# A change to a kernel

A Trainium2 kernel in Tile for eight cores. Each change is traced through the code before it is run; then its result is given, and at the end why.

## The inputs

From the reference program:

~~~python
kernel_name = 'mk_conv_attn_hybrid_d2_conv_nchw384_2a8d00'
~~~

The reference program's inputs, by name, type and shape, before any split over the cores:

~~~text
x: bfloat16 [8, 384, 32, 32]
L0_conv_qkv_w: bfloat16 [384, 1152]
L0_conv_qkv_b: bfloat16 [1152]
L0_conv_proj_w: bfloat16 [384, 384]
L0_conv_proj_b: bfloat16 [384]
L0_conv_mlp_w1: bfloat16 [2, 192]
L0_conv_mlp_b1: bfloat16 [192]
L0_conv_mlp_w2: bfloat16 [192, 8]
L0_conv_mlp_b2: bfloat16 [8]
L1_attn_qkv_w: bfloat16 [1152, 384]
L1_attn_proj_w: bfloat16 [384, 384]
L1_attn_proj_b: bfloat16 [384]
L1_ffn_W1: bfloat16 [1536, 384]
L1_ffn_b1: bfloat16 [1536]
L1_ffn_W2: bfloat16 [384, 1536]
L1_ffn_b2: bfloat16 [384]
~~~

## The kernel

This version passes the check below. Parts that the changes do not touch are left out, as marked.

~~~python
import math
from collections import deque
from contextlib import ExitStack
import numpy as np
import ml_dtypes
import concourse.bass as bass
import concourse.tile as tile
from concourse import mybir
from concourse.libnrt import PhysicalAddress
from concourse.replica_groups import get_dma_mask_from_physical, logical_to_physical_core_id
F32 = mybir.dt.float32
BF = mybir.dt.bfloat16
ALU = mybir.AluOpType
ACTF = mybir.ActivationFunctionType
AX = mybir.AxisListType
L = 128.0 - 1e-5
HOT = {(0, 1, 3), (1, 1, 2)}
BIG = 2.0**100
def input_shard_spec():
    return {"x": (("core_a", "core_b", "hbm"), None, None, None)}
def _consts():
    c = {}
    A = np.zeros((128, 3, 32), np.float32)
    AT = np.zeros((32, 3, 128), np.float32)
    for ch in range(384):
        A[ch % 128, ch // 128, ch // 12] = 1.0 / 12
        AT[ch // 12, ch // 128, ch % 128] = 1.0
    c["A"] = A.reshape(128, 96)
    c["AT"] = AT.reshape(32, 384)
    G1 = np.zeros((128, 12, 5), np.float32)
    for o in range(1535):
# ... lines 32 to 35 left out
    M = np.full((128, 2), BIG, np.float32)
    M[127, 0] = 0.0
# ... lines 38 to 43 left out
    for h in range(2):
        rows = slice(64 * h, 64 * h + 64)
        for t in range(4):
            i8[rows, t, 2 * t + h] = 1.0
            t8[2 * t + h, t, rows] = 1.0
    b = np.concatenate(
        [eye, eye - blk / 64.0, i8.reshape(128, 32), t8.reshape(128, 512), G1.reshape(128, 60), G2.reshape(128, 15)], 1
    )
    g = np.full((3, 63, 64), 31.0, np.float32)
    g[0] = np.arange(-31, 33)[None, :]
    g[1] = np.arange(-31, 32)[:, None]
    return c, b, g.reshape(3, 4032)
PE, ACT, DVE, POOL, SP = (
    mybir.EngineType.PE,
    mybir.EngineType.Activation,
    mybir.EngineType.DVE,
    mybir.EngineType.Pool,
    mybir.EngineType.SP,
)
OFF = dict(
    E=0, hid=32, xb=48, xg=54, xgr=150.25, grid=60, tabS=68, wqp=76.5, wq0=82.5, hold=32,
    w1n=132, wp1n=139, w1T=57.5, F1=48, F2=57, y1=66, t1b=66, tsq=72, xp=78,
    qT=90, kT=98, V0=106, O0=114, wp0n=122, OT0=126, t2=90, t2b=102, u=108, O1=114, tsq2=120,
    t1=132, V1=144, qk1=150.25, OT1=126, wp1T=162.25, AT=162.5, A=164, y2=132, res=144, rt2=150.25,
    f1n=6, f2n=15, ymx=26, ymn=27, gathA=30, gathB=0,
)
LIVE = {"t2", "rt2", "y1", "F2", "ymx", "ymn", "gathA", "gathB", "y2", "res"}
SAFE = dict(
    xb=0, wq0=6, wqp=13, xg=19, hid=28, grid=40, tabS=48, xgr=28, qT=34, kT=42, V0=50, E=102,
    w1n=134, wp1n=141, wp0n=143.5, A=146, AT=146.5, V1=156.25, sM=148, smb=162.375, sdg=25,
    w1T=6, wp1T=15.5, OT0=19, O0=102, t1=108, t1b=120, tsq=126, qk1=28, OT1=42, O1=48,
    t2b=102, tsq2=0, u=28, f1n=132, f2n=141, F1=6,
)
def kernel(tc: tile.TileContext, ins: dict, outs: list) -> None:
    nc = tc.nc
    out = outs[0]
    V, S, P, T = nc.vector, nc.scalar, nc.gpsimd, nc.tensor
    es = ExitStack()
    AR = es.enter_context(tc.tile_pool(name="arena", bufs=1))
    K = es.enter_context(tc.tile_pool(name="keep", bufs=1))
    W = es.enter_context(tc.tile_pool(name="work", bufs=2))
    PT = es.enter_context(tc.tile_pool(name="pt", bufs=8))
    dram = es.enter_context(tc.tile_pool(name="dram", bufs=1, space=bass.MemoryType.DRAM))
    psS = es.enter_context(tc.tile_pool(name="psS", bufs=2, space=bass.MemoryType.PSUM))
    psA = es.enter_context(tc.tile_pool(name="psA", bufs=2, space=bass.MemoryType.PSUM))
    psM = es.enter_context(tc.tile_pool(name="psM", bufs=2, space=bass.MemoryType.PSUM))
    cache, mode = {}, []
    def big(nm, shape, dt):
        key = nm if nm in LIVE or not mode else "safe_" + nm
        if key not in cache:
            cache[key] = AR.tile(shape, dt, name=key, offset=int((OFF if key == nm else SAFE)[nm] * 1024))
        return cache[key]
    def keep(shape, dt, name):
        if name not in cache:
            cache[name] = K.tile(shape, dt, name=name)
        return cache[name]
    def wf():
        return W.tile([128, 512], F32, name="wf", tag="wf", bufs=4)
    def wb():
        return W.tile([128, 512], BF, name="wb", tag="wb", bufs=8)
    def pm_():
        return psM.tile([128, 512], F32, name="pm")
    cf, cb, cg = _consts()
    def const(nm, arr, dt, eng):
        if dt == BF:
            arr = arr.astype(ml_dtypes.bfloat16)
        h = nc.inline_tensor(np.ascontiguousarray(arr))
        t = big(nm, list(arr.shape), dt) if nm in OFF else keep(list(arr.shape), dt, name="c_" + nm)
        eng.dma_start(out=t[:], in_=h[:, :])
        return t
    man = tc.manual_schedule(engines={PE, ACT, DVE, POOL})
    man.__enter__()
    rca = keep([128, 14, 8], F32, "rca")
    tbr = keep([128, 2], F32, "tbr")
    loaded = []
    def body(safe):
        w1m = keep([3, 192], BF, name="w1m")
        nc.sync.dma_start(out=w1m[0:2, :], in_=ins["L0_conv_mlp_w1"][:, :])
        grid = const("grid", cg, BF, nc.scalar)
        nc.sync.dma_start(out=w1m[2:3, :], in_=ins["L0_conv_mlp_b1"].rearrange("(o p) -> o p", o=1))
        S.preload_act_table_set("gelu_and_others")
        x = ins["x"].rearrange("o (t p) h w -> p (o t) (h w)", p=128)
        xb = big("xb", [128, 3, 1024], BF)
        nc.sync.dma_start(out=xb[:, 0, :], in_=x[:, 0, :])
        nc.sync.dma_start(out=xb[:, 1, :], in_=x[:, 1, :])
        nc.sync.dma_start(out=xb[:, 2, :], in_=x[:, 2, :])
        wq0 = big("wq0", [128, 3, 1152], BF)
        for ct in range(3):
            nc.sync.dma_start(out=wq0[:, ct, :], in_=ins["L0_conv_qkv_w"].rearrange("(t p) o -> p t o", p=128)[:, ct, :])
        cA = const("A", cf["A"], F32, nc.gpsimd)
        cAT = const("AT", cf["AT"], F32, nc.gpsimd)
        w2p = keep([128, 2, 32], BF, name="w2p")
        V.memset(w2p[:], 0.0)
        w2v = ins["L0_conv_mlp_w2"]
        nc.gpsimd.dma_start(out=w2p[:, 0, 0:8], in_=w2v[0:128, :])
        nc.gpsimd.dma_start(out=w2p[0:64, 1, 0:8], in_=w2v[128:192, :])
        nc.gpsimd.dma_start(out=w2p[64:128, 1, 0:8], in_=w2v[128:192, :])
        b2m = keep([128, 1], BF, name="b2m")
        V.memset(b2m[:], 0.0)
        for g in range(4):
            nc.gpsimd.dma_start(out=b2m[32 * g : 32 * g + 8, :], in_=ins["L0_conv_mlp_b2"].rearrange("(p o) -> p o", o=1))
        bq = keep([128, 8], BF, name="bq")
        V.memset(bq[:], 0.0)
        qkb = ins["L0_conv_qkv_b"]
        for h in range(2):
            nc.gpsimd.dma_start(
                out=bq[64 * h : 64 * h + 48, :], in_=qkb[0:768].rearrange("(j h d) -> d h j", h=2, d=48)[:, h, :]
            )
# ... lines 152 to 156 left out
        bv = keep([128, 3], BF, name="bv")
        w1n = big("w1n", [128, 9, 384], BF)
        nc.sync.dma_start(out=w1n[:], in_=ins["L1_attn_qkv_w"].rearrange("(t p) c -> p t c", p=128))
        wp0n = big("wp0n", [128, 3, 384], BF)
        nc.sync.dma_start(out=wp0n[:], in_=ins["L0_conv_proj_w"].rearrange("(t p) c -> p t c", p=128))
        nc.sync.dma_start(out=bv[:], in_=qkb[768:1152].rearrange("(t p) -> p t", p=128))
        bp0 = keep([128, 3], BF, name="bp0")
        nc.sync.dma_start(out=bp0[:], in_=ins["L0_conv_proj_b"].rearrange("(t p) -> p t", p=128))
        wp1n = big("wp1n", [128, 3, 384], BF)
        nc.sync.dma_start(out=wp1n[:], in_=ins["L1_attn_proj_w"].rearrange("(t p) c -> p t c", p=128))
        mhalf = keep([128, 4], F32, name="mhalf")
        P.memset(mhalf[:], -0.5)
        wqp = big("wqp", [128, 3, 8, 2, 64], BF)
        P.memset(wqp[:], 0.0)
        V1 = big("V1", [128, 8, 6, 65], BF)
        P.memset(V1[:, :, :, 64:65], 1.0)
        def warm(n):
            for _ in range(n):
                ps = pm_()
                T.matmul(ps[:], eye, cB[:, 288:800], start=True, stop=True)
        hid = big("hid", [128, 6 * 1008], BF)
        def hidden(k):
            ps = psS.tile([128, 2, 512], F32, name="ps")
            for q in range(2):
                if k < 4:
                    m0 = (2 * k + q) * 504
                    T.matmul(ps[:, q, 0:504], w1m[:, 0:128], grid[:, m0 : m0 + 504], start=True, stop=True)
                else:
                    for r in range(2):
                        m0 = r * 2016 + (2 * (k - 4) + q) * 504
                        T.matmul(
                            ps[64 * r : 64 * r + 64, q, 0:504], w1m[:, 128:192], grid[:, m0 : m0 + 504], start=True, stop=True
                        )
            S.activation(
                hid[:, k * 1008 : k * 1008 + 1008].rearrange("p (q n) -> p q n", q=2),
                ps[:, :, 0:504],
                ACTF.Gelu,
                scale=1.0 / 31.0,
            )
        w1rs = keep([128, 9], F32, name="w1rs")
        def rowsum(j):
            jk = wb()
            V.tensor_scalar(
                jk[:, 0:384], w1n[:, j, :], -1.0 / 384, None, op0=ALU.mult, op1=ALU.add, accum_out=w1rs[:, j : j + 1]
            )
        st = keep([128, 3, 2, 6], F32, name="st")
# ... lines 203 to 209 left out
        for k in range(5):
            hidden(k)
        pg = pm_()
        for ct in range(3):
            T.matmul(pg[0:32, 0:2], cA[:, ct * 32 : ct * 32 + 32], mv[:, ct, :], start=ct == 0, stop=False)
# ... lines 215 to 227 left out
        ps = psS.tile([128, 2, 512], F32, name="ps")
# ... lines 229 to 246 left out
        tab = cache.setdefault("tab", None) or dram.tile([8, 4032], BF, name="tab")
# ... lines 248 to 250 left out
        E = big("E", [128, 8, 2048], BF)
# ... lines 252 to 258 left out
        E4 = E[:].rearrange("p h (x u) -> p h x u", u=64)
# ... lines 260 to 273 left out
        def l0_qk(j, hf, eng="v"):
# ... lines 275 to 295 left out
        def l0_v(kt, eng="v"):
            ps = pm_()
            for ct in range(3):
                T.matmul(
                    ps[:, 0:384], xgr[:, ct, kt * 128 : kt * 128 + 128], wq0[:, ct, 768:1152], start=ct == 0, stop=ct == 2
                )
            src = ps[:, 0:384].rearrange("p (h d) -> p h d", d=48)
            if eng == "v":
                V.tensor_copy(V0[:, kt, :, 0:48], src)
            else:
                S.activation(V0[:, kt, :, 0:48], src, ACTF.Copy)
# ... lines 307 to 315 left out
        bp1f, fb1f, fb2f = vecf[:, 0:3], vecf[:, 3:15], vecf[:, 15:18]
# ... lines 317 to 319 left out
        onesf = keep([128, 128], F32, name="onesf")
        eyef = keep([128, 128], F32, name="eyef")
# ... lines 322 to 330 left out
        def late_x():
            pb = pm_()
            for ct in range(3):
                for k in range(3):
                    T.matmul(
                        pb[:, ct : ct + 1], wp0n[:, k, ct * 128 : ct * 128 + 128], bv[:, k : k + 1], start=k == 0, stop=k == 2
                    )
            V.tensor_tensor(bp0f[:], pb[:, 0:3], bp0[:], op=ALU.add)
        w1T = big("w1T", [128, 3, 1152], BF)
        wp1T = big("wp1T", [128, 3, 384], BF)
        def l1_weights():
            rs = w1rs
            for j0 in range(0, 9, 3):
                def red(j0=j0):
                    for j in range(j0, j0 + 3):
                        P.tensor_scalar(w1n[:, j, :], w1n[:, j, :], 1.0, rs[:, j : j + 1], op0=ALU.mult, op1=ALU.add)
                yield red
            for j0 in range(0, 9, 3):
                for ct in range(3):
                    def tr(j0=j0, ct=ct):
                        ps = pm_()
                        for j in range(j0, j0 + 3):
                            T.matmul(
                                ps[:, (j - j0) * 128 : (j - j0) * 128 + 128],
                                w1n[:, j, ct * 128 : ct * 128 + 128],
                                cen if j < 6 else eye,
                                start=True,
                                stop=True,
                            )
                        V.tensor_copy(w1T[:, ct, j0 * 128 : j0 * 128 + 384], ps[:, 0:384])
                    yield tr
            for ct in range(3):
                def trp(ct=ct):
                    ps = pm_()
                    for j in range(3):
                        T.matmul(
                            ps[:, j * 128 : j * 128 + 128], wp1n[:, j, ct * 128 : ct * 128 + 128], eye, start=True, stop=True
                        )
                    V.tensor_copy(wp1T[:, ct, :], ps[:, 0:384])
# ... lines 370 to 377 left out
        OT1 = big("OT1", [128, 2, 4, 384], BF)
        s0 = 48.0**-0.5
        class Block:
            def __init__(self, l, hf, p):
                self.l, self.hf, self.p = l, hf, p
                self.hs = slice(hf * 512, hf * 512 + 512)
                self.pt = {}
            def scores(self, kt, dst=None):
                k, q, o = (kT, qT, 0) if self.l == 0 else (qk1, qk1, 3)
                ps = psS.tile([128, 2, 512], F32, name="ps")
                for h in range(2):
                    r = slice(64 * h, 64 * h + 64)
                    T.matmul(
                        ps[:, h, :], k[r, o + self.p, kt * 128 : kt * 128 + 128], q[r, self.p, self.hs], start=True, stop=True
                    )
                pt = PT.tile([128, 2, 512], BF, name="pt", tag="pt", bufs=8) if dst is None else dst
                S.activation(pt[:], ps[:], ACTF.Exp, scale=s0 if self.l == 0 else 0.125)
                self.pt[kt] = pt
            def emult(self, kt, eng):
                off = 28 - 4 * kt
                pt = self.pt[kt][:].rearrange("p h (x y) -> p h x y", y=32)
                eng.tensor_tensor(
                    pt,
                    pt,
                    E4[:, 2 * self.p : 2 * self.p + 2, self.hf * 16 : self.hf * 16 + 16, off : off + 32],
                    op=ALU.mult,
                )
            def pv(self, kt, head=None):
                pt = self.pt[kt]
                if kt == 0 and head is None:
                    n = 1 if self.l == 0 else 2
                    self.acc = [psA.tile([128, 512], F32, name="acc") for r in range(n)]
                for h in range(2) if head is None else (head,):
                    for c in range(4):
                        if self.l == 0:
                            g = h * 4 + c
                            o, v = self.acc[0][:, g * 49 : g * 49 + 49], V0[:, kt, 2 * self.p + h, :]
                            first, last = g == 0, g == 7
                        else:
                            o, v = self.acc[h][:, c * 65 : c * 65 + 65], V1[:, kt, 2 * self.p + h, :]
                            first, last = c == 0, c == 3
                        T.matmul(
                            o, pt[:, h, c * 128 : c * 128 + 128], v, start=kt == 0 and first, stop=kt == 7 and last
                        )
            def exact(self):
                k, q, o = (kT, qT, 0) if self.l == 0 else (qk1, qk1, 3)
                n = 1 if self.l == 0 else 2
                self.acc = [psA.tile([128, 512], F32, name="acc") for r in range(n)]
                M, mb, dg = big("sM", [128, 512], F32), big("smb", [128, 512], F32), big("sdg", [128, 128], F32)
                def logits(kt, h):
                    ps = psS.tile([128, 2, 512], F32, name="ps")
                    r = slice(64 * h, 64 * h + 64)
                    T.matmul(
                        ps[:, 0, :],
                        k[r, o + self.p, kt * 128 : kt * 128 + 128],
                        q[r, self.p, self.hs],
                        start=True,
                        stop=True,
                    )
                    tq = wf()
                    if self.l == 0:
                        off = 28 - 4 * kt
                        V.scalar_tensor_tensor(
                            tq[:].rearrange("p (x y) -> p x y", y=32),
                            ps[:, 0, :].rearrange("p (x y) -> p x y", y=32),
                            s0,
                            E4[:, 2 * self.p + h, self.hf * 16 : self.hf * 16 + 16, off : off + 32],
                            op0=ALU.mult,
                            op1=ALU.add,
                        )
                    else:
                        V.tensor_scalar(tq[:], ps[:, 0, :], 0.125, None, op0=ALU.mult)
                    return tq
                for h in range(2):
                    for kt in range(8):
                        tq = logits(kt, h)
                        if kt == 0:
                            V.tensor_copy(M[:], tq[:])
                        else:
                            V.tensor_tensor(M[:], M[:], tq[:], op=ALU.max)
                    for c in range(4):
                        cs = slice(c * 128, c * 128 + 128)
                        ps = pm_()
                        T.transpose(ps[:, 0:128], M[:, cs], eyef[:])
                        mx = W.tile([128, 1], F32, name="mx")
                        V.tensor_reduce(mx[:], ps[:, 0:128], axis=AX.X, op=ALU.max)
                        V.tensor_scalar(dg[:], eyef[:], mx[:, 0:1], -1.0, op0=ALU.mult, op1=ALU.mult)
                        ps = pm_()
                        T.matmul(ps[:, 0:128], onesf[:], dg[:], start=True, stop=True)
                        V.tensor_copy(mb[:, cs], ps[:, 0:128])
                    for kt in range(8):
                        tq = logits(kt, h)
                        V.tensor_tensor(tq[:], tq[:], mb[:], op=ALU.add)
                        pt = PT.tile([128, 2, 512], BF, name="pt", tag="pt", bufs=8)
                        S.activation(pt[:, h, :], tq[:], ACTF.Exp)
                        self.pt[kt] = pt
                        self.pv(kt, h)
                self.finish()
            def finish(self):
                rc = rca[:, (0 if self.l == 0 else 8) + 4 * self.hf + self.p - self.l * self.hf, :]
                if self.l == 0:
                    a = self.acc[0][:, 0:392].rearrange("p (h c e) -> p h c e", h=2, e=49)
                    V.reciprocal(rc, a[:, :, :, 48])
                    V.tensor_tensor(
                        OT0[:, self.hf, :, self.p * 96 : self.p * 96 + 96].rearrange("p c (h d) -> p h c d", h=2),
                        a[:, :, :, 0:48],
                        rc.rearrange("p (h c) -> p h c", h=2).unsqueeze(3).to_broadcast([128, 2, 4, 48]),
                        op=ALU.mult,
                    )
                else:
                    for h in range(2):
                        a = self.acc[h][:, 0:260].rearrange("p (c e) -> p c e", e=65)
                        V.reciprocal(rc[:, 4 * h : 4 * h + 4], a[:, :, 64])
                        c0 = (2 * self.p + h) * 64
                        V.tensor_tensor(
                            OT1[:, self.hf, :, c0 : c0 + 64],
                            a[:, :, 0:64],
                            rc[:, 4 * h : 4 * h + 4].unsqueeze(2).to_broadcast([128, 4, 64]),
                            op=ALU.mult,
                        )
        def flip(l, hf, ct, eng="v"):
            OT, O = (OT0, O0) if l == 0 else (OT1, O1)
            ps = pm_()
            for c in range(4):
                T.matmul(
                    ps[:, c * 128 : c * 128 + 128], OT[:, hf, c, ct * 128 : ct * 128 + 128], eye, start=True, stop=True
                )
            if eng == "v":
                V.tensor_copy(O[:, ct, hf * 512 : hf * 512 + 512], ps[:])
            else:
                S.activation(O[:, ct, hf * 512 : hf * 512 + 512], ps[:], ACTF.Copy)
        chain, quick, back = deque(), deque(), []
        def drive(steps, pvs, post, rate):
            n, done, i, mul, last = len(steps), 0, 0, 0, 0
            when = {}
            while i < n or done < len(pvs) or chain or quick:
                if i < n:
                    b, kt, dst = steps[i]
# ... lines 516 to 518 left out
                for _ in range(2):
                    if done < len(pvs):
                        b, kt, lag = pvs[done]
                        if (id(b), kt) in when and when[id(b), kt] + lag <= i:
                            b.pv(kt)
                            done += 1
                            if kt == 7:
                                b.finish()
                                key = (b.l, b.hf, b.p)
                                for q, (gap, f) in enumerate(post.get(key, [])):
                                    if len(post[key]) == 1:
                                        quick.append((i + 2, f))
                                    else:
                                        chain.append((i + (0 if key in HOT else 2) if q == 0 else 0, gap, f))
                                if key == (1, 1, 2):
                                    late = [t for t in chain if t[2] in ffn_first]
                                    rest = [(0, t[1], t[2]) for t in chain if t[2] not in ffn_first]
                                    chain.clear()
                                    chain.extend(rest[:5] + [(0, 0, t[2]) for t in late] + rest[5:])
                busy = False
                while quick and quick[0][0] <= i:
                    quick.popleft()[1]()
                    busy = True
                for _ in range(rate(i)):
                    if chain and chain[0][0] <= i and last + chain[0][1] <= i:
                        chain.popleft()[2]()
                        last = i
                        busy = True
                live = [t for t in back if t[0] <= i]
                need = 0
                for j, t in enumerate(live):
                    need = max(need, -(-(j + 1) // max(1, t[1] - i)))
                if i < n and not busy and need == 0:
                    warm(1)
                for t in live[:need]:
                    t[2]()
                    back.remove(t)
                for _ in range(2):
                    if mul < i and mul < n and steps[mul][0].l == 0 and i >= 5:
                        b, kt, _ = steps[mul]
                        b.emult(kt, P if mul % 4 == 1 and (mul < 16 or 48 < mul < 58) else V)
                        when[id(b), kt] = i
                        mul += 1
                i += 1
        def l0_proj(hf, ct):
            hs = slice(hf * 512, hf * 512 + 512)
            ps = pm_()
            for k in range(3):
                T.matmul(ps[:], wp0n[:, k, ct * 128 : ct * 128 + 128], O0[:, k, hs], start=k == 0, stop=k == 2)
# ... lines 568 to 576 left out
        def l1_qk(hf, js, fast):
# ... lines 578 to 581 left out
                def mm(j=j):
                    ps = pm_()
                    for ct in range(3):
                        T.matmul(ps[:], w1T[:, ct, j * 128 : j * 128 + 128], t1b[:, ct, hs], start=ct == 0, stop=ct == 2)
                    raw, sq = wb(), wb()
                    V.tensor_copy(raw[:], ps[:])
                    if fast:
                        S.activation(sq[:], ps[:], ACTF.Square)
                    else:
                        V.tensor_tensor(sq[:], raw[:], raw[:], op=ALU.mult)
                    raws.append(raw)
                    sqs.append(sq)
                yield mm
            rt = []
            def nrm():
                r = W.tile([8, 512], BF, name="r8", bufs=2)
                rt.append(r)
                ps = pm_()
                for i in range(n):
                    T.matmul(ps[0 : 2 * n, :], i8[:, i, 0 : 2 * n], sqs[i][:], start=i == 0, stop=i == n - 1)
                ln = W.tile([8, 512], F32, name="ln8", bufs=1)
                S.activation(ln[0 : 2 * n, :], ps[0 : 2 * n, :], ACTF.Ln)
                S.activation(r[0 : 2 * n, :], ln[0 : 2 * n, :], ACTF.Exp, bias=cb63[0 : 2 * n, 0:1], scale=-0.5)
            yield nrm
            for i, j in enumerate(js):
                def ap(i=i, j=j):
                    bc = pm_()
                    T.matmul(bc[:], t8[0 : 2 * n, i, :], rt[0][0 : 2 * n, :], start=True, stop=True)
                    V.tensor_tensor(qk1[:, j, hs], raws[i][:], bc[:], op=ALU.mult)
                yield ap
        def l1_v(hf):
            rt = []
            def stats():
                r1 = W.tile([128, 4], F32, name="r1", bufs=2)
# ... lines 616 to 624 left out
                mm = W.tile([128, 4, 2], F32, name="mm")
                V.tensor_scalar(mm[:], ps[:, 0:8].rearrange("p (k q) -> p k q", q=2), 1.0 / 384, None, op0=ALU.mult)
                vr = W.tile([128, 4], F32, name="vr")
# ... lines 628 to 653 left out
        def mk(f, *a):
            return lambda: f(*a)
# ... lines 656 to 659 left out
        def l1_proj(hf, ct):
            hs = slice(hf * 512, hf * 512 + 512)
            ps = pm_()
            for p in range(3):
                T.matmul(ps[:], wp1T[:, p, ct * 128 : ct * 128 + 128], O1[:, p, hs], start=p == 0, stop=p == 2)
            V.scalar_tensor_tensor(t2[:, ct, hs], ps[:], bp1f[:, ct : ct + 1], t1[:, ct, hs], op0=ALU.add, op1=ALU.add)
            if hf == 0:
                P.tensor_copy(t2b[:, ct, hs], t2[:, ct, hs])
                V.tensor_tensor(tsq2[:, ct, hs], t2b[:, ct, hs], t2b[:, ct, hs], op=ALU.mult)
            else:
                S.activation(t2b[:, ct, hs], t2[:, ct, hs], ACTF.Copy)
                S.activation(tsq2[:, ct, hs], t2[:, ct, hs], ACTF.Square)
        def ln2(hf):
# ... lines 673 to 696 left out
            for ct in range(3):
                def b(ct=ct):
                    mn, rr = st2
                    df = wf()
                    (P if hf == 0 or ct == 2 else V).tensor_tensor(df[:], t2[:, ct, hs], mn[:], op=ALU.subtract)
                    V.tensor_tensor(u[:, ct, hs], df[:], rr[:], op=ALU.mult)
                yield b
        F1 = big("F1", [128, 3, 1536], BF)
        F2 = big("F2", [128, 12, 384], BF)
        def ffn_weights():
# ... lines 707 to 709 left out
            nc.sync.dma_start(out=f2n[:], in_=ins["L1_ffn_W2"].rearrange("(t p) c -> p t c", p=128))
            for (wn, nt, nf, G, mask, dst, cnt, nm) in (
                (f1n, 12, 384, G1, cM[:, 0:1], F1, 307 * 384, "1"),
                (f2n, 3, 1536, G2, cM[:, 1:2], F2, 76 * 1536, "2"),
            ):
                gm = keep([128, 5], F32, name="gm" + nm)
                mt = keep([128, nt], F32, name="mt" + nm)
                def mean(wn=wn, gm=gm, mt=mt, nt=nt, nf=nf, G=G):
                    ps = pm_()
                    pieces = [(k, f) for k in range(nt) for f in range(0, nf, 128)]
                    for i, (k, f) in enumerate(pieces):
                        T.matmul(
                            ps[:, 0:5],
                            wn[:, k, f : f + 128],
                            G[:, 5 * k : 5 * k + 5],
                            start=i == 0,
                            stop=i == len(pieces) - 1,
                        )
                    V.tensor_copy(gm[:], ps[:, 0:5])
                def bcast(gm=gm, mt=mt, nt=nt, G=G, cnt=cnt):
                    ps = pm_()
                    T.matmul(ps[:, 0:5], onesf[:], gm[:], start=True, stop=True)
                    gb = W.tile([128, 5], F32, name="gb")
                    V.tensor_scalar(gb[:], ps[:, 0:5], -BIG / cnt, None, op0=ALU.mult)
                    sel = W.tile([128, 60], F32, name="sel")
# ... lines 735 to 739 left out
                    )
                    V.tensor_reduce(mt[:], sel[:, 0 : 5 * nt].rearrange("p (k g) -> p k g", g=5), axis=AX.X, op=ALU.add)
                yield mean
                yield bcast
                step = max(1, nt // 4)
                for k0 in range(0, nt, step):
                    def dif(k0=k0, step=step, wn=wn, mt=mt, nt=nt, mask=mask):
                        for k in range(k0, k0 + step):
                            P.tensor_scalar(
                                wn[:, k, :],
                                wn[:, k, :],
                                mask if k == nt - 1 else BIG,
                                mt[:, k : k + 1],
                                op0=ALU.mult,
                                op1=ALU.add,
                            )
                    yield dif
                for k0 in range(0, nt, 4):
                    kn = min(4, nt - k0)
                    for c in range(nf // 128):
                        def tr(c=c, k0=k0, kn=kn, wn=wn, dst=dst):
                            ps = pm_()
                            for k in range(kn):
                                T.matmul(
                                    ps[:, k * 128 : k * 128 + 128],
                                    wn[:, k0 + k, c * 128 : c * 128 + 128],
                                    eye,
                                    start=True,
                                    stop=True,
                                )
                            V.tensor_scalar(
                                dst[:, c, k0 * 128 : (k0 + kn) * 128],
                                ps[:, 0 : kn * 128],
                                1.0,
                                -1.0,
                                op0=ALU.min,
                                op1=ALU.max,
                            )
                        yield tr
        y1 = big("y1", [128, 12, 1024], BF)
        y1m = keep([128, 26], F32, name="y1m")
        P.memset(y1m[:], 0.0)
        ymx = big("ymx", [128, 512], BF)
        ymn = big("ymn", [128, 512], BF)
        def ymset():
            P.memset(ymx[:], 0.0)
            P.memset(ymn[:], 0.0)
        def ffn1(hf, o):
            hs = slice(hf * 512, hf * 512 + 512)
            ps = pm_()
            for ct in range(3):
                T.matmul(ps[:], F1[:, ct, o * 128 : o * 128 + 128], u[:, ct, hs], start=ct == 0, stop=ct == 2)
            if hf == 0 or o % 4 == 3:
                V.tensor_scalar(
                    y1[:, o, hs],
                    ps[:],
                    fb1f[:, o : o + 1],
                    None,
                    op0=ALU.add,
                    op1=ALU.max,
                    accum_out=y1m[:, 12 * hf + o : 12 * hf + o + 1],
                )
            else:
                S.activation(y1[:, o, hs], ps[:], ACTF.Identity, bias=fb1f[:, o : o + 1])
                V.tensor_tensor(ymx[:], ymx[:], y1[:, o, hs], op=ALU.max)
            V.tensor_tensor(ymn[:], ymn[:], y1[:, o, hs], op=ALU.min)
        back.append((0, 3, mk(l0_qk, 4, 1, "s")))
        for kt in range(8):
            back.append((0, kt // 2 + 6, mk(l0_v, kt, "v" if kt % 4 == 3 else "s")))
        for p in range(1, 4):
            for j, hf in ((p, 0), (p + 4, 0), (p + 4, 1), (p, 1)):
                back.append((0, 8 * p + (4 if (j, hf) == (p + 4, 1) else 0), mk(l0_qk, j, hf, "s" if p == 1 else "v")))
        back.append((0, 33, late_x))
        for j in range(9):
            rowsum(j)
        if not safe:
            V.tensor_reduce(tbr[:, 0:1], tabS[:], axis=AX.X, op=ALU.max)
            V.tensor_reduce(tbr[:, 1:2], tabS[:], axis=AX.X, op=ALU.min)
        for f in l1_weights():
            back.append((6, 36, f))
        back.sort(key=lambda t: t[1])
        b0 = {(hf, p): Block(0, hf, p) for hf in range(2) for p in range(4)}
        b1 = {(hf, p): Block(1, hf, p) for hf in range(2) for p in range(3)}
        hold = None if safe else big("hold", [128, 8, 2, 512], BF)
        steps = [(b0[hf, p], kt, None) for hf in range(2) for p in range(4) for kt in range(8)]
        for p in range(3):
            for kt in range(4):
                steps.append((b1[0, p], kt, None if p == 0 or safe else hold[:, 4 * p - 4 + kt, :, :]))
        steps += [(b1[0, p], kt, None) for p in range(3) for kt in range(4, 8)]
        steps += [(b1[1, p], kt, None) for p in range(3) for kt in range(8)]
        pvs = [(b0[hf, p], kt, 1 if (hf, p) == (1, 3) and kt > 3 else 3 if (hf, p) != (0, 0) else 1) for hf in range(2) for p in range(4) for kt in range(8)]
        pvs += [(b1[hf, p], kt, 4 if kt < 2 else 2) for hf in range(2) for p in range(3) for kt in range(8)]
        def fl(l, hf, ct, eng="v"):
            return (1, mk(flip, l, hf, ct, eng))
        pj = {hf: [mk(l0_proj, hf, ct) for ct in range(3)] for hf in range(2)}
        a03, a14, a25 = (list(l1_qk(0, js, False)) for js in ([0, 3], [1, 4], [2, 5]))
        v0, v1 = list(l1_v(0)), list(l1_v(1))
        k1 = list(l1_qk(1, [3, 4, 5], True))
        pr = {hf: [mk(l1_proj, hf, ct) for ct in range(3)] for hf in range(2)}
        ln = {hf: list(ln2(hf)) for hf in range(2)}
        rt2 = big("rt2", [128, 3, 1024], BF)
        def early(ct):
            S.activation(
                rt2[:, ct, :].rearrange("p (y x) -> p x y", x=32), t2[:, ct, :].rearrange("p (x y) -> p x y", y=32), ACTF.Copy
            )
        flag = keep([1, 1], mybir.dt.int32, "flag")
        def vet():
            bad = keep([128, 6], F32, "bad")
            flat = rca[:].rearrange("p a b -> p (a b)")
            V.tensor_reduce(bad[:, 0:1], flat, axis=AX.X, op=ALU.max)
            V.tensor_reduce(bad[:, 1:2], flat, axis=AX.X, op=ALU.min)
            V.tensor_scalar(bad[:, 2:3], bad[:, 0:1], 1e20, None, op0=ALU.is_gt)
            V.scalar_tensor_tensor(bad[:, 3:4], bad[:, 1:2], 1e-30, bad[:, 2:3], op0=ALU.is_lt, op1=ALU.add)
            V.scalar_tensor_tensor(bad[:, 4:5], tbr[:, 0:1], 4e8, bad[:, 3:4], op0=ALU.is_gt, op1=ALU.add)
            V.scalar_tensor_tensor(bad[:, 5:6], tbr[:, 1:2], 2.5e-9, bad[:, 4:5], op0=ALU.is_lt, op1=ALU.add)
            ps = pm_()
            T.matmul(ps[0:1, 0:1], onesf[:, 0:1], bad[:, 5:6], start=True, stop=True)
            V.tensor_copy(flag[:], ps[0:1, 0:1])
        def load():
            loaded.append(nc.values_load(flag[0:1, 0:1], min_val=0, max_val=768))
# ... lines 860 to 882 left out
        def serial():
# ... lines 884 to 896 left out
                    b0[hf, p].exact()
            for hf in range(2):
                for ct in range(3):
                    flip(0, hf, ct)
                for ct in range(3):
                    l0_proj(hf, ct)
            for hf in range(2):
                for js in ([0, 3], [1, 4], [2, 5]):
                    for f in l1_qk(hf, js, False):
                        f()
                for f in l1_v(hf):
                    f()
            for hf in range(2):
                for p in range(3):
                    b1[hf, p].exact()
            ymset()
            for f in ffn_weights():
                f()
            for hf in range(2):
                for ct in range(3):
                    flip(1, hf, ct)
                for ct in range(3):
                    l1_proj(hf, ct)
                for f in ln2(hf):
                    f()
                for o in range(12):
                    ffn1(hf, o)
            for ct in range(3):
                early(ct)
        if safe:
            serial()
            return None
        q1 = list(l1_qk(1, [0, 1, 2], False))
        for k, f in enumerate(q1):
            back.append((76 + k if k < 3 else 81 if k == 3 else 80 + k, 87, f))
        back.append((74, 80, ymset))
        fw = list(ffn_weights())
        w1f, w2f = fw[: 2 + 4 + 9], fw[2 + 4 + 9 :]
        for k, f in enumerate(w1f):
            back.append((76 + 2 * k if k < 2 else 79 if k < 6 else 82 + k, 77 + 2 * k if k < 2 else 80 if k < 6 else 99, f))
        for k, f in enumerate(w2f):
            back.append((80 + 2 * k if k < 2 else 86 if k < 5 else 96, 81 + 2 * k if k < 2 else 87 if k < 5 else 111, f))
        back.sort(key=lambda t: t[1])
        drive(steps, pvs, post, lambda i: 2 if 60 <= i < 112 else 1 if i < 60 else 40)
        return t2, rt2, y1, y1m, ymx, ymn, F2, b2r, ones, onesf, eyef, warm, flag
    t2, rt2, y1, y1m, ymx, ymn, F2, b2r, ones, onesf, eyef, warm, flag = body(False)
    (unsafe,) = loaded
    with tc.If(unsafe < 1, preferred_fallthrough_block=False) as safe_so_far:
        pass
    with safe_so_far.Else():
        mode.append(True)
        body(True)
    ov = out.rearrange("b (t p) h w -> t p b (h w)", p=128)
    gathA = big("gathA", [128, 3, 3, 1024], BF)
    gathB = big("gathB", [128, 3, 4, 1024], BF)
    def gather(cc, sems, gath, src, own, ranks):
        n = len(ranks)
        for arm in tc.SwitchCoreId([POOL, SP]):
            rank = arm.logical % 8
# ... lines 956 to 985 left out
    gather(cc, cc.sems[0:3], gathA, rt2, False, (5, 6, 7))
    def gamma(mx, n, nm):
        g1 = keep([128, 1], F32, name=nm + "1")
        V.tensor_reduce(g1[:], mx[:, 0:n], axis=AX.X, op=ALU.max)
        ps = pm_()
        T.transpose(ps[0:1, 0:128], g1[:], eyef[:])
        g2 = keep([1, 4], F32, name=nm + "2")
        V.tensor_reduce(g2[:, 0:1], ps[0:1, 0:128], axis=AX.X, op=ALU.max)
        V.tensor_scalar(g2[:, 1:2], g2[:, 0:1], 1e-5, 1.0 / 128.0, op0=ALU.add, op1=ALU.mult)
        V.reciprocal(g2[:, 0:1], g2[:, 1:2])
        V.tensor_scalar(g2[:, 2:3], g2[:, 1:2], -L, None, op0=ALU.mult)
        V.tensor_scalar(g2[:, 1:2], g2[:, 1:2], L, None, op0=ALU.mult)
        ps = pm_()
        T.matmul(ps[:, 0:3], onesf[0:1, :], g2[:, 0:3], start=True, stop=True)
        g = keep([128, 3], F32, name=nm)
        V.tensor_copy(g[:], ps[:, 0:3])
        return g
    V.tensor_reduce(y1m[:, 24:25], ymx[:], axis=AX.X, op=ALU.max)
    V.tensor_reduce(y1m[:, 25:26], ymn[:], axis=AX.X, op=ALU.max, apply_absolute_value=True)
    y2p = {}
    for ct in range(2):
        tt = psS.tile([128, 2, 512], F32, name="ps")
        for hf in range(2):
            y2p[ct, hf] = tt[:, hf, :]
    for hf in range(2):
        y2p[2, hf] = psA.tile([128, 512], F32, name="acc")[:]
    for ct in range(3):
        for hf in range(2):
            T.matmul(y2p[ct, hf], b2r[:, ct * 128 : ct * 128 + 128], ones[0:1, 0:1].to_broadcast([1, 512]), start=True, stop=False)
    g1 = gamma(y1m, 26, "ga")
    warm(14)
    for o in range(12):
        V.tensor_scalar(y1[:, o, :], y1[:, o, :], g1[:, 1:2], g1[:, 2:3], op0=ALU.min, op1=ALU.max)
        S.activation(y1[:, o, :], y1[:, o, :], ACTF.Gelu, scale=g1[:, 0:1])
        for ct in range(3):
# ... lines 1021 to 1031 left out
        for hf in range(2):
# ... lines 1033 to 1038 left out
        for hf in range(2):
# ... lines 1040 to 1054 left out
~~~

## The check

Each version is built for the chip and then run in the instruction-level simulator with its race detector on. The run must end, and the outputs must be finite and agree with the reference within bounds. A version can fail by a data race, a semaphore race, a deadlock, NaN or inf, wrong values, a read of memory that it has not written, or a refusal by the build. The simulator fills memory that was never written with NaN and refuses most reads of bytes that still belong to an earlier tile. Tile gives a tile its slot at its first write; tiles of one tag take their slots in the order in which the code first writes them, while other ready work may be reordered; a deadlock over slots is found when the kernel is built. The race detector takes semaphore waits and drains, with what follows from them, as order. Queue order serves between TensorE's matmuls and transposes, except in the row-tile case below; on another engine it does not order a compute instruction's write after an earlier compute instruction's read, whatever the distance. It also counts as data races, when nothing orders them, two engines on one PSUM bank and 32-partition quadrant, reads included; two matmuls from different row tiles of one tiling mode into one bank and quadrant; and two Pool instructions in which different Q7 cores both read or both write the same 16 partitions, the cores being counted from each operand's start partition. A wait on an engine's compute instruction covers its earlier compute instructions. Most reads of SBUF or PSUM bytes last written under another tensor's name are refused, padding included.

## Change 1, to the kernel above

~~~diff
--- before.py
+++ after.py
@@ -70,10 +70,34 @@
 LIVE = {"t2", "rt2", "y1", "F2", "ymx", "ymn", "gathA", "gathB", "y2", "res"}
 SAFE = dict(
     xb=0, wq0=6, wqp=13, xg=19, hid=28, grid=40, tabS=48, xgr=28, qT=34, kT=42, V0=50, E=102,
-    w1n=134, wp1n=141, wp0n=143.5, A=146, AT=146.5, V1=156.25, sM=148, smb=162.375, sdg=25,
+    w1n=134, wp1n=141, wp0n=143.5, A=146, AT=146.5, V1=156.25, sL=66, sM=148, smb=162.375, sdg=25,
     w1T=6, wp1T=15.5, OT0=19, O0=102, t1=108, t1b=120, tsq=126, qk1=28, OT1=42, O1=48,
     t2b=102, tsq2=0, u=28, f1n=132, f2n=141, F1=6,
 )
+class Aside:
+    def __init__(self, nc, scratch):
+        self.nc, self.scratch = nc, scratch
+    def _sbuf(self, x):
+        if not isinstance(x, bass.AP) or x.tensor.space != bass.MemoryType.PSUM:
+            return x
+        t = self._view(x)
+        self.nc.scalar.activation(t, x, ACTF.Copy)
+        return t
+    def _view(self, x):
+        t = self.scratch()[0 : x.shape[0], 0 : math.prod(x.shape[1:])]
+        return t.rearrange("p (a b) -> p a b", b=x.shape[2]) if len(x.shape) == 3 else t
+    def scalar_tensor_tensor(self, out, in0, scalar, in1, op0, op1):
+        t = self._view(in0)
+        self.tensor_scalar(t, in0, scalar, None, op0=op0)
+        self.tensor_tensor(out, t, in1, op=op1)
+    def __getattr__(self, op):
+        if op in ("bn_stats", "bn_aggr", "tensor_reduce", "reciprocal"):
+            return getattr(self.nc.vector, op)
+        def run(out, *a, **k):
+            if "accum_out" in k:
+                return getattr(self.nc.vector, op)(out, *a, **k)
+            return getattr(self.nc.gpsimd, op)(out, *(self._sbuf(x) for x in a), **k)
+        return run
 def kernel(tc: tile.TileContext, ins: dict, outs: list) -> None:
     nc = tc.nc
     out = outs[0]
@@ -117,6 +141,7 @@
     tbr = keep([128, 2], F32, "tbr")
     loaded = []
     def body(safe):
+        V = Aside(nc, wf) if safe else nc.vector
         w1m = keep([3, 192], BF, name="w1m")
         nc.sync.dma_start(out=w1m[0:2, :], in_=ins["L0_conv_mlp_w1"][:, :])
         grid = const("grid", cg, BF, nc.scalar)
@@ -423,53 +448,45 @@
                 k, q, o = (kT, qT, 0) if self.l == 0 else (qk1, qk1, 3)
                 n = 1 if self.l == 0 else 2
                 self.acc = [psA.tile([128, 512], F32, name="acc") for r in range(n)]
-                M, mb, dg = big("sM", [128, 512], F32), big("smb", [128, 512], F32), big("sdg", [128, 128], F32)
-                def logits(kt, h):
-                    ps = psS.tile([128, 2, 512], F32, name="ps")
+                lg, M, mb, dg = (big(nm, [128, w], F32) for nm, w in (("sL", 4096), ("sM", 512), ("smb", 512), ("sdg", 128)))
+                for h in range(2):
                     r = slice(64 * h, 64 * h + 64)
-                    T.matmul(
-                        ps[:, 0, :],
-                        k[r, o + self.p, kt * 128 : kt * 128 + 128],
-                        q[r, self.p, self.hs],
-                        start=True,
-                        stop=True,
-                    )
-                    tq = wf()
-                    if self.l == 0:
-                        off = 28 - 4 * kt
-                        V.scalar_tensor_tensor(
-                            tq[:].rearrange("p (x y) -> p x y", y=32),
-                            ps[:, 0, :].rearrange("p (x y) -> p x y", y=32),
-                            s0,
-                            E4[:, 2 * self.p + h, self.hf * 16 : self.hf * 16 + 16, off : off + 32],
-                            op0=ALU.mult,
-                            op1=ALU.add,
+                    for kt in range(8):
+                        ps = psS.tile([128, 2, 512], F32, name="ps")
+                        T.matmul(
+                            ps[:, 0, :],
+                            k[r, o + self.p, kt * 128 : kt * 128 + 128],
+                            q[r, self.p, self.hs],
+                            start=True,
+                            stop=True,
                         )
-                    else:
-                        V.tensor_scalar(tq[:], ps[:, 0, :], 0.125, None, op0=ALU.mult)
-                    return tq
-                for h in range(2):
+                        tq = lg[:, kt * 512 : kt * 512 + 512]
+                        S.activation(tq, ps[:, 0, :], ACTF.Copy, scale=s0 if self.l == 0 else 0.125)
+                        if self.l == 0:
+                            off = 28 - 4 * kt
+                            tv = tq.rearrange("p (x y) -> p x y", y=32)
+                            P.tensor_tensor(
+                                tv,
+                                tv,
+                                E4[:, 2 * self.p + h, self.hf * 16 : self.hf * 16 + 16, off : off + 32],
+                                op=ALU.add,
+                            )
+                    nc.vector.tensor_reduce(M[:], lg[:].rearrange("p (k q) -> p q k", q=512), axis=AX.X, op=ALU.max)
+                    ps = pm_()
+                    for c in range(4):
+                        T.transpose(ps[:, c * 128 : c * 128 + 128], M[:, c * 128 : c * 128 + 128], eyef[:])
+                    mx = W.tile([128, 4], F32, name="mx")
+                    nc.vector.tensor_reduce(mx[:], ps[:].rearrange("p (c q) -> p c q", q=128), axis=AX.X, op=ALU.max)
+                    ps = pm_()
+                    for c in range(4):
+                        P.tensor_scalar(dg[:], eyef[:], mx[:, c : c + 1], -1.0, op0=ALU.mult, op1=ALU.mult)
+                        T.matmul(ps[:, c * 128 : c * 128 + 128], onesf[:], dg[:], start=True, stop=True)
+                    S.activation(mb[:], ps[:], ACTF.Copy)
                     for kt in range(8):
-                        tq = logits(kt, h)
-                        if kt == 0:
-                            V.tensor_copy(M[:], tq[:])
-                        else:
-                            V.tensor_tensor(M[:], M[:], tq[:], op=ALU.max)
-                    for c in range(4):
-                        cs = slice(c * 128, c * 128 + 128)
-                        ps = pm_()
-                        T.transpose(ps[:, 0:128], M[:, cs], eyef[:])
-                        mx = W.tile([128, 1], F32, name="mx")
-                        V.tensor_reduce(mx[:], ps[:, 0:128], axis=AX.X, op=ALU.max)
-                        V.tensor_scalar(dg[:], eyef[:], mx[:, 0:1], -1.0, op0=ALU.mult, op1=ALU.mult)
-                        ps = pm_()
-                        T.matmul(ps[:, 0:128], onesf[:], dg[:], start=True, stop=True)
-                        V.tensor_copy(mb[:, cs], ps[:, 0:128])
-                    for kt in range(8):
-                        tq = logits(kt, h)
-                        V.tensor_tensor(tq[:], tq[:], mb[:], op=ALU.add)
+                        tq = lg[:, kt * 512 : kt * 512 + 512]
+                        P.tensor_tensor(tq, tq, mb[:], op=ALU.add)
                         pt = PT.tile([128, 2, 512], BF, name="pt", tag="pt", bufs=8)
-                        S.activation(pt[:, h, :], tq[:], ACTF.Exp)
+                        S.activation(pt[:, h, :], tq, ACTF.Exp)
                         self.pt[kt] = pt
                         self.pv(kt, h)
                 self.finish()
@@ -789,6 +806,9 @@
             ps = pm_()
             for ct in range(3):
                 T.matmul(ps[:], F1[:, ct, o * 128 : o * 128 + 128], u[:, ct, hs], start=ct == 0, stop=ct == 2)
+            if safe:
+                S.activation(y1[:, o, hs], ps[:], ACTF.Identity, bias=fb1f[:, o : o + 1])
+                return
             if hf == 0 or o % 4 == 3:
                 V.tensor_scalar(
                     y1[:, o, hs],
@@ -921,6 +941,13 @@
                     f()
                 for o in range(12):
                     ffn1(hf, o)
+            nc.vector.tensor_reduce(
+                y1m[:, 0:1],
+                y1[:].rearrange("p o n -> p (o n)"),
+                axis=AX.X,
+                op=ALU.max,
+                apply_absolute_value=True,
+            )
             for ct in range(3):
                 early(ct)
         if safe:
~~~

### Trace

1. Hunks in order.
 - `SAFE` gains `sL=66`, an arena offset in KiB.
 - Class `Aside` is added. It routes vector-style calls to `nc.gpsimd`, copies PSUM inputs through ScalarE into a scratch tile, and keeps four ops plus anything with `accum_out` on `nc.vector`.
 - `body` rebinds `V` to `Aside(nc, wf)` when `safe`; tag `wf` has 4 slots of [128, 512] F32.
 - `exact` now writes eight logit blocks into `lg`, which is `sL`, [128, 4096] F32. It reduces them with one strided reduce, packs four transposes into one `pm`, and packs four `onesf` matmuls into another.
 - `ffn1` in the safe branch writes `y1` by one ScalarE Identity and returns.
 - `serial` gains an absolute-max reduce of `y1` into `y1m[:, 0:1]`, before its `early` calls.

2. `Aside` operands. Is PSUM kept away from Pool? `run` maps every positional input through `_sbuf`, and a PSUM `x` is replaced by `t` after `self.nc.scalar.activation(t, x, ACTF.Copy)`. The printed calls pass tensors positionally and ops by keyword, for example `V.tensor_tensor(qk1[:, j, hs], raws[i][:], bc[:], op=ALU.mult)`. There `bc` becomes a [128, 512] scratch. `V.tensor_scalar(dst..., ps[:, 0 : kn * 128], 1.0, -1.0, ...)` needs at most 512 columns, which fits. No printed safe call through `V` writes PSUM.

3. Rank of the view. `_view` restores three dimensions only. In `finish` for layer 0 the input `a[:, :, :, 0:48]` is [128, 2, 4, 48], so `t` is a flat [128, 384]. The copy then has a 4-D source and a 2-D destination of equal count, in order (h, c, d). The following Pool `tensor_tensor` has a 4-D output, the flat `t`, and a 4-D broadcast `rc`. Does equal count suffice? The passing `V.reciprocal(rc, a[:, :, :, 48])` has [128, 8] against [128, 2, 4], which shows that the builder accepts equal counts for that op. For `tensor_tensor` no printed line settles it. Element order would be right if accepted, since the flat order equals the order of the other two. This stays a modest risk of refusal.

4. `scalar_tensor_tensor` in `l1_proj`: `t` is one `wf`, and the copy of `ps` is a second. The Pool `tensor_scalar` adds `bp1f[:, ct : ct + 1]`, then `tensor_tensor` adds `t1`. The result equals `(ps + bp1) + t1`. Two live scratch tiles fit in 4 slots. In the `ln2` tail, `df` is one more, and `mn`, `rr` come from left-out lines, as do some of the calls in `l0_qk`, `l0_proj`, `l1_v` and `serial`; these are not judged.

5. `exact`, h = 0. At kt = 0 `tq = lg[:, 0:512]`, at kt = 3 it is 1536:2048, at kt = 7 it is 3584:4096, so all 4096 columns are written before the reduce. The scale is `s0` or 0.125 as before, and E is added in place by Pool. The view `"p (k q) -> p q k"` gives 512 outputs over 8 keys, matching `M`. The [128, 4] `mx` receives the maximum of each transposed 128-column piece.

6. Packed matmuls. Four transposes share one bank in disjoint columns, and then four `start=True` matmuls share that of another `pm` tile. Does a later start flag damage an earlier piece? The Trainium skill's PSUM page says that `first_mm` clears bits and leaves data, and nothing accumulates here, so the pieces survive. `dg` is rewritten for each c after the matmul has read it. That is a tile access on two engines which the framework tracks, and the operand is SBUF. `mb` is copied after all four. The sign is negative through -1.0, and `P.tensor_tensor(tq, tq, mb[:], op=ALU.add)` subtracts the maximum. The h = 1 pass overwrites `lg` after the Exp reads. The values are sound.

7. Accumulator groups. `self.pv(kt, h)` is unchanged: for layer 0, `start` holds at kt = 0, g = 0 only, so the h = 1 columns find clear bits. This closes on `first, last = g == 0, g == 7`.

8. `y1m` in the safe branch. `P.memset(y1m[:], 0.0)` precedes the reduce into column 0. `ymset()` zeroes `ymx` and `ymn`, and the early return leaves them zero, so the outer reduces give 0 in columns 24 and 25. `gamma` then takes the absolute maximum over all of `y1`. All 12 × 2 pieces of `y1` are written before it. `fb1f` is an SBUF bias. This closes.

9. Placement of `sL`. Its size is 4096 × 4 = 16,384 B, so it occupies 66 to 82 KiB. Which tiles share that range? `V0` at 50 ends at 56.125 KiB, `O1` at 54, and `E` starts at 102. The safe-only tiles do not collide. `y1=66` is [128, 12, 1024] BF, 24,576 B, at 66 to 90 KiB, and it is in `LIVE`. With `key = nm if nm in LIVE or not mode`, the safe body reuses the very `y1` tile of the fast body.

10. Lifetime of that `y1`. It is first written by `ffn1` in `body(False)`, inside `drive`. It is written again at the end of `serial`, and used after the conditional in `V.tensor_scalar(y1[:, o, :], ...)`, the Gelu and its matmuls. It is one cached tile, so one allocation spans all of these. Between its first write and its last read, `exact` in the safe body first writes `sL` into the same bytes.

11. Does the old `SAFE` map ever place a tile over a LIVE tile already written by the fast body? `t2` is 90 to 102: `E` begins at 102. `rt2` is 150.25 to 156.25: `sM` ends at 150 and `V1` begins at 156.25. `ymx` and `ymn` are 26 to 28: `sdg` ends at 25.5 and `hid` begins at 28. `F2` is 57 to 66: `V0` ends at 56.125. `y1` is 66 to 90: nothing is there. `gathA` at 30 is overlapped, but it is written only after the conditional. So `sL` is the first arena tile laid over a still-live one.

12. Consequence. A tile obtains its place at its first write, once the tile holding those bytes is released, and a release depends on every accessor. The release of `y1` needs the final Gelu and its matmuls, which follow the safe body. The safe body cannot pass `sL`'s first activation until `y1` is released. That is a cycle, independent of whether the branch is taken, and it would be found at build. The remaining doubt is whether tiles with an explicit `offset` are held by the allocator or ordered only by address overlap; in the latter case the data flow is harmless, since `y1` is fully rewritten after `sL`.

13. Weighing. Met first is the `sL` over `y1` overlap, a slot deadlock at build if offset tiles follow tile lifetimes. Behind it is the 2-D against 4-D operand of step 3. Values, PSUM use and scratch counts on the printed lines hold. The forecast is a deadlock found by the build, with a pass as the main alternative.

Verdict before the run: it deadlocks (chance of passing: 36 in 100).

### Result

The version deadlocked.

~~~text
concourse.bass_interp.DeadlockException: Deadlock detected!
Tile ps_3598 (needed by I-3599, InstMatmult from kernel.py::456) is waiting for a slot of tag 'ps' (without tag= or offset=, a tile's tag is its name) of pool 'psS' (bufs=2); all of that tag's slots are held by ps_3590, ps_3594.
Tile safe_sL_3586 (needed by I-3592, InstActivation from kernel.py::464) is waiting for a slot of tag 'offset=67584 bytes=16384 bufs=1 align_bytes=32' of pool 'arena' (bufs=1); live tiles on the bytes of that tag's free slots: y1_365.
Tile safe_f1n_7027 (needed by I-7028, InstDMACopy from kernel.py::725) is waiting for a slot of tag 'offset=135168 bytes=9216 bufs=1 align_bytes=32' of pool 'arena' (bufs=1); live tiles on the bytes of that tag's free slots: safe_E_3199.
If the tiles on a line above must be live at the same time, raise bufs= for their tag or give some of them another tag.
If tiles on the same bytes must be live at the same time, give one of them other bytes, for example with offset= or a larger ring window.
Core 0, ins I-3593, InstTensorTensor from kernel.py::468 deadlocked waiting for instruction I-3592, InstActivation from kernel.py::464 to complete in instruction I-3593
Core 0, ins I-3596, InstActivation from kernel.py::464 deadlocked waiting for instruction I-3592, InstActivation from kernel.py::464 to start in instruction I-3596
Core 0, ins I-3597, InstTensorTensor from kernel.py::468 deadlocked waiting for instruction I-3596, InstActivation from kernel.py::464 to complete in instruction I-3597
Core 0, ins I-3597, InstTensorTensor from kernel.py::468 deadlocked waiting for instruction I-3593, InstTensorTensor from kernel.py::468 to start in instruction I-3597
Core 0, ins I-3600, InstActivation from kernel.py::464 deadlocked waiting for instruction I-3599, InstMatmult from kernel.py::456 to complete in instruction I-3600
[cut]
~~~

## Trying a fix

Steps 9 to 12 found this. The message's offset=67584 is 66 KiB, bytes=16384 is `sL`, and `y1_365` is the live `y1`. The waits of `ps_3598` and `safe_f1n_7027` follow. Reusing the `t2` tile for six blocks and `wf` for two needs no new arena bytes.

~~~diff
--- before.py
+++ after.py
@@ -71,5 +71,5 @@
 SAFE = dict(
     xb=0, wq0=6, wqp=13, xg=19, hid=28, grid=40, tabS=48, xgr=28, qT=34, kT=42, V0=50, E=102,
-    w1n=134, wp1n=141, wp0n=143.5, A=146, AT=146.5, V1=156.25, sL=66, sM=148, smb=162.375, sdg=25,
+    w1n=134, wp1n=141, wp0n=143.5, A=146, AT=146.5, V1=156.25, sM=148, smb=162.375, sdg=25,
     w1T=6, wp1T=15.5, OT0=19, O0=102, t1=108, t1b=120, tsq=126, qk1=28, OT1=42, O1=48,
     t2b=102, tsq2=0, u=28, f1n=132, f2n=141, F1=6,
@@ -449,7 +449,9 @@
                 n = 1 if self.l == 0 else 2
                 self.acc = [psA.tile([128, 512], F32, name="acc") for r in range(n)]
-                lg, M, mb, dg = (big(nm, [128, w], F32) for nm, w in (("sL", 4096), ("sM", 512), ("smb", 512), ("sdg", 128)))
+                lg = big("t2", [128, 3, 1024], F32)[:].rearrange("p t n -> p (t n)")
+                M, mb, dg = (big(nm, [128, w], F32) for nm, w in (("sM", 512), ("smb", 512), ("sdg", 128)))
                 for h in range(2):
                     r = slice(64 * h, 64 * h + 64)
+                    tqs = []
                     for kt in range(8):
                         ps = psS.tile([128, 2, 512], F32, name="ps")
@@ -461,5 +463,6 @@
                             stop=True,
                         )
-                        tq = lg[:, kt * 512 : kt * 512 + 512]
+                        tq = lg[:, kt * 512 : kt * 512 + 512] if kt < 6 else wf()[:]
+                        tqs.append(tq)
                         S.activation(tq, ps[:, 0, :], ACTF.Copy, scale=s0 if self.l == 0 else 0.125)
                         if self.l == 0:
@@ -472,5 +475,7 @@
                                 op=ALU.add,
                             )
-                    nc.vector.tensor_reduce(M[:], lg[:].rearrange("p (k q) -> p q k", q=512), axis=AX.X, op=ALU.max)
+                    nc.vector.tensor_reduce(M[:], lg.rearrange("p (k q) -> p q k", q=512), axis=AX.X, op=ALU.max)
+                    for tq in tqs[6:]:
+                        nc.vector.tensor_tensor(M[:], M[:], tq, op=ALU.max)
                     ps = pm_()
                     for c in range(4):
@@ -484,5 +489,5 @@
                     S.activation(mb[:], ps[:], ACTF.Copy)
                     for kt in range(8):
-                        tq = lg[:, kt * 512 : kt * 512 + 512]
+                        tq = tqs[kt]
                         P.tensor_tensor(tq, tq, mb[:], op=ALU.add)
                         pt = PT.tile([128, 2, 512], BF, name="pt", tag="pt", bufs=8)
~~~

`t2` holds 3072 F32 columns, exactly six blocks, and is already one cached tile that `l1_proj` rewrites after every `exact`. Two of the four `wf` slots carry blocks 6 and 7, and `finish` needs one more at a time. No new arena tile remains to wait on `y1`. The left-out lines could still use `t2` earlier than expected, and the new Pool paths through `Aside` have not yet been simulated. A pass is more likely than not. Chance of passing: 77 in 100.

The patched version passed the check.

The run confirms that with `sL` gone the build finds slots for every tile and that the values agree; the patched version was not run on a chip. The patch cures the fault for the check. It gives up part of the change: one strided reduce now covers six blocks, two more maxima follow, and two of the four `wf` slots stay occupied during each head's pass. That the left-out lines do not use `t2` in between was an inference. Nothing printed shows whether the checked run takes the safe branch, so the pass shows that its code builds but may say nothing of the values that it computes.

## Why change 1 failed

The deciding rule, from the message, is that a tile with an explicit offset gets its slot at first write only once no live tile holds those bytes. It does not help that the data would be rewritten anyway: the slot goes by the tile's lifetime. Here the release of the live tile lies behind the body that waits for it.

Before the change the safe body placed no new tile at 66 to 90 KiB; it only used the cached `y1` there. Its logits went through the rotating `wf` slots, block by block, and were computed again for the second pass, so no arena range had to hold eight blocks at once.

On a chip. The build stops while the instructions are being ordered, so no program exists and nothing reaches a chip.

The trace in hindsight. The forecast was right, and for the real cause. Steps 9 to 12 decided it.

The result settles step 12's doubt: tiles with an explicit offset are held by lifetime, since the message gives the offset as part of the tag and lists the live tile on its bytes. Step 3's doubt, a flat scratch beside 4-D operands, closes as far as a refusal by the build goes, because the patched version leaves `Aside` and `finish` alone and is built. The calls that step 4 set aside rest on left-out lines.

The chance of 36 was generous once the cycle was on paper.

To carry over. When a change adds a tile at a fixed arena offset inside a conditional body, compare its byte range with every tile that is first written before that body and still used after it; if they overlap and the release of the live tile lies behind the body, the new tile can never get its slot, even where the data would be rewritten anyway.
